# A change to a kernel

A Trainium2 kernel in raw Bass. Each change is traced through the code before it is run; then its result is given, and at the end why.

## The inputs

From the reference program:

~~~python
kernel_name = 'mk_gnn_ffn_d1_gnn_r8_61dbb5'
~~~

The reference program's inputs, by name, type and shape:

~~~text
x: float32 [1250, 512]
src: int32 [41250]
dst: int32 [41250]
L0_gnn_W1: float32 [128, 512]
L0_gnn_b1: float32 [128]
L0_gnn_W2: float32 [64, 128]
L0_gnn_b2: float32 [64]
L0_gnn_Wd1: float32 [128, 64]
L0_gnn_bd1: float32 [128]
L0_gnn_Wd2: float32 [256, 128]
L0_gnn_bd2: float32 [256]
L0_gnn_Wd3: float32 [512, 256]
L0_gnn_bd3: float32 [512]
L0_ffn_expert_weights: float32 [512, 2]
L0_ffn_expert_indices: int32 [512, 2]
L0_ffn_w1: float32 [8, 512, 256]
L0_ffn_w2: float32 [8, 256, 512]
~~~

## The kernel

This version passes the check below. Parts that the changes do not touch are left out, as marked.

~~~python
from contextlib import ExitStack
import concourse.bass as bass
from concourse import mybir
ALU = mybir.AluOpType
ACT = mybir.ActivationFunctionType
AX = mybir.AxisListType
F32 = mybir.dt.float32
BF16 = mybir.dt.bfloat16
FP16 = mybir.dt.float16
F32R = mybir.dt.float32r
I32 = mybir.dt.int32
P = 128
EPS = 1e-5
def ceil_div(a, b):
    return -(-a // b)
def gnn_moe(nc, x, src, dst, W1T, b1, W2T, b2, Wd1T, bd1, Wd2T, bd2, Wd3T, bd3, gate_w, gate_i,
            w1, w2, out):
    N, D = x.shape
    E = src.shape[0]
    HID, LAT = W1T.shape[1], W2T.shape[1]
    DEC1, DEC2 = Wd1T.shape[1], Wd2T.shape[1]
    T, TOPK = gate_w.shape
    NE, _, FF = w1.shape
    KD, KF = D // P, FF // P
    CH = ceil_div(N, P)
    TAIL = N - (CH - 1) * P
    NP = CH * P
    TC = T // P
    GROUP = 2
    WINDOW = 11
    STEP = 16
    COLS = CH * WINDOW
    BATCH = 8
    ROWT = 4
    ROWG = ROWT // GROUP
    BG = BATCH // GROUP
    ROWS = ceil_div(E, ROWT * P)
    TILES = ROWS * ROWT
    GROUPS = TILES // GROUP
    NBATCH = ceil_div(TILES, BATCH)
    WIDE = 40
    WIDE_LAST = 48
    NPW = NP + 24
    SLOTS = 160
    MORE = SLOTS - P
    J = TC * TOPK
    RING = 4
    BUILD_BANKS = 4
    SLOW = 10
    NWIN = ceil_div(NP, SLOW)
    FULL = E // (ROWT * P)
    LEFT = E - FULL * ROWT * P
    NO_SOURCE = 8191
    FULL_BATCHES = NBATCH - 1
    LAST_TILES = TILES - FULL_BATCHES * BATCH
    FIRSTS = ceil_div(E, P)
    assert CH * WIDE_LAST <= 512 and T % P == 0 and ROWS <= P and N + WIDE_LAST <= NPW and NWIN * SLOW == NP and STEP * CH <= 256
    assert RING == BUILD_BANKS and LEFT > 0 and ROWS == FULL + 1 and BATCH == 2 * ROWT and LAST_TILES == ROWT
    EARLY = 8
    PACE = [4 * c - max(0, c - 7) for c in range(CH)]
    TRANSPOSED = [1 + b for b in PACE]
    SQUARED = [2 + b for b in PACE]
    PROJECTED = [3 + b for b in PACE]
    CENTRED = 2
    JUDGED = 6
    ADVANCE = BG * (WINDOW - 1)
    FINAL = [NBATCH - 1 - (NP - WIDE_LAST - P * (c + 1)) // ADVANCE for c in range(CH - 1)]
    COUNTED = [b + BUILD_BANKS - 1 for b in FINAL[0:EARLY]]
    assert FULL_BATCHES % BUILD_BANKS == 0 and JUDGED < PROJECTED[2] < COUNTED[0] and COUNTED[-1] < FULL_BATCHES
    SPANS = [(a, min(512, NP - a)) for a in range(0, NP, 512)]
    CHUNKS = [(a // P, (a + n) // P) for a, n in SPANS]
    assert len(SPANS) == 3 and SPANS[0][1] == T
    ctx = ExitStack()
    with ctx:
        def sb(name, shape, dt=F32):
            return ctx.enter_context(nc.sbuf_tensor(name, shape, dt))
        def sb2(name, shape, dt, second):
            with nc.sbuf_tensor(name, shape, dt) as first:
                pass
            size = first.bytes() // P // 4
            return first, sb(second, [P, size], F32R)
        def sem(name):
            return ctx.enter_context(nc.semaphore(name))
        bank = [ctx.enter_context(nc.psum_tensor(f"bank{i}", [P, 512], F32)) for i in range(8)]
        x_sb = sb("x_sb", [P, CH, D])
        w1t_sb = sb("w1t_sb", [P, KD, HID])
        w1c = sb("w1c", [P, KD, HID + 1])
# ... lines 88 to 115 left out
        W_HI = 3
# ... lines 117 to 122 left out
        RING_LEN = max(RING * BATCH * (P + COLS), 5 * NP + J * SLOTS)
        ring, ring_r = sb2("ring", [P, RING_LEN], BF16, "ring_r")
# ... lines 125 to 132 left out
        H_RAW = 3
# ... lines 134 to 136 left out
        TP = NBATCH * BATCH
# ... lines 138 to 147 left out
        PACKED_BITS = 6
        PACKED = 1 << PACKED_BITS
        WORDS = 1
# ... lines 151 to 154 left out
        NV = 3 * ROWG + 2
        viol = sb("viol", [ROWS, NV])
        NZ = FULL_BATCHES + 3
# ... lines 158 to 164 left out
        zt = xnt_flat[:, NP:2 * NP]
        xg_t = xnt_r[:, 2 * NP:2 * NP + 4 * KD * SLOTS].rearrange("p (b k h t) -> p b k h t", b=2, h=2, k=KD)
        xn2t = xnt_r[:, 2 * NP:2 * NP + KD * T].rearrange("p (k t) -> p k t", k=KD)
        dinv_row = xnt_flat[:, 2 * NP:3 * NP]
        xn = sb("xn", [P, 2, D])
        SWEPT = 4
        sweep = xn[:, :, :].rearrange("p a n -> p (a n)").bitcast(BF16).rearrange("p (i n) -> p i n", i=SWEPT)
        XG = 3
        xg = ring_flat[:, 0:XG * 2 * D].rearrange("p (b h n) -> p b h n", b=XG, h=2)
        hs_raw = ring_flat[:, XG * 2 * D:XG * 2 * D + KF * SLOTS].rearrange("p (k t) -> p k t", k=KF)
        hs_part = ring_flat[:, XG * 2 * D + KF * SLOTS:XG * 2 * D + 2 * KF * SLOTS].rearrange("p (k t) -> p k t", k=KF)
        hs = at2_r[:, 4 * NP:4 * NP + 4 * KF * SLOTS].rearrange("p (b h k t) -> p b h k t", b=2, h=2, k=KF)
        x2_more = at2_flat[:, 3 * NP:3 * NP + 2 * D].rearrange("p (b n) -> p b n", b=2)
        KEPT = 3
        y_out = [at2_flat[:, o:o + 2 * D].rearrange("p (h n) -> p h n", h=2) for o in (0, 2 * D, 8 * D)]
        rank_hot = ring[:, 5 * NP:5 * NP + J * SLOTS].rearrange("p (j n) -> p j n", j=J)
        skey = xn[:, :, :].rearrange("p a n -> p (a n)")[:, 0:3 * TP].rearrange("p (k t) -> p k t", k=3)
        hi_win = ring_flat[:, BATCH * P // 2:BATCH * P // 2 + TP]
        iota_slots = sb("iota_slots", [P, SLOTS], FP16)
        iota_dst = sb("iota_dst", [P, COLS], FP16)
        iota_chunk = sb("iota_chunk", [P, CH], FP16)
        before = sb("before", [P, P], BF16)
        VALUES = 5
# ... lines 188 to 230 left out
        x2_rows = nc.dram_tensor("x2_rows", [T + 1, D], F32).ap()
# ... lines 232 to 322 left out
        s_d3 = sem("s_d3")
        s_x2 = sem("s_x2")
        s_mv2 = sem("s_mv2")
        s_std2 = sem("s_std2")
# ... lines 327 to 344 left out
        s_gathered = [sem(f"s_gathered{i}") for i in range(3)]
        s_xgT = sem("s_xgT")
        s_xg_hi = sem("s_xg_hi")
        s_xg_lo = sem("s_xg_lo")
        s_whi_act = sem("s_whi_act")
        s_up_sp = sem("s_up_sp")
        s_hs_part = sem("s_hs_part")
        s_hs_sum = sem("s_hs_sum")
        s_gelu_sp = sem("s_gelu_sp")
        s_hs_hi = sem("s_hs_hi")
        s_hs_lo = sem("s_hs_lo")
        s_down_sp = sem("s_down_sp")
        s_y = sem("s_y")
        s_y_more = sem("s_y_more")
        s_added = [sem(f"s_added{i}") for i in range(2)]
        s_slots = sem("s_slots")
        s_value = sem("s_value")
        s_up = sem("s_up")
        s_gelu = sem("s_gelu")
        s_hhi = sem("s_hhi")
        s_hlo = sem("s_hlo")
        s_down = sem("s_down")
        s_acc = sem("s_acc")
        s_out = sem("s_out")
        s_out_rest = sem("s_out_rest")
        block = ctx.enter_context(nc.Block())
        NEARLY = 9
        NCONST = 12
        SOON = 16
        PAD_ROW = (ROWS - 1) // 32 * 32
        NWG = 10
        HALF = ceil_div(CH, 2)
        HALVES = [(0, HALF), (HALF, CH)]
        WARM = 9
        SECOND_ROOTS = 4
        H2_BANK = [3, 7, 3]
        D1_BANK = [3, 2, 3]
        D2_BANKS = [(0, 1), (0, 1), (2, 3)]
        def by_tile(of, a, b):
            return of[:, a * ROWT:b * ROWT].rearrange("p (r t) k -> p t r k", t=ROWT)
        def by_row(of, a, b):
            return of[:, 0:TILES].rearrange("p (t r) -> p t r", t=ROWT)[:, :, a:b].unsqueeze(3).to_broadcast(
                [P, ROWT, b - a, 2])
        def is_slow(eng):
            eng.wait_ge(s_slow, 1)
            _, (v,) = nc.values_load_multi_w_load_instructions(
                slow_i[0:1, 0:1], engines=[eng.engine], min_val=0, max_val=1,
                skip_runtime_bounds_check_because="the flag is clamped to 0 and 1 when it is made")
            return v
        def is_path(eng, which):
            eng.wait_ge(s_path, 2)
            _, (v,) = nc.values_load_multi_w_load_instructions(
                path_i[0:1, which:which + 1], engines=[eng.engine], min_val=0, max_val=1,
                skip_runtime_bounds_check_because="the flag is 0 or 1")
            return v
        def weights(e):
            return [ew1[:, e].rearrange("p k n -> p (k n)"), ew2[:, e].rearrange("p k n -> p (k n)")]
        def weights_lo(e):
            return [ew1_r[:, e * w1_len:(e + 1) * w1_len], ew2_r[:, e * w2_len:(e + 1) * w2_len]]
        def weights_hi(e, slots=W_HI):
            place = w_hi[:, e % slots] if e % slots < W_HI else w_hi_more
            return [place[:, 0:w1_len], place[:, w1_len:]]
        def own_blocks(of, width):
            step = width + P
            flat = of[:, :, :].rearrange("p c n -> p (c n)")
            most = flat[:, 0:(CH - 1) * step].rearrange("p (c n) -> p c n", n=step)[:, :, 0:P]
            return most, flat[:, (CH - 1) * step:(CH - 1) * step + P].unsqueeze(1)
        def normal(c):
            return xn[:, c] if c < 2 else x2_more[:, c - 2]
        def load_edges(eng, k, a, loaded):
            eng.dma_start(edges[0:FULL, k, :],
                          a[0:FULL * rowlen].rearrange("(r e) -> r e", e=rowlen)).then_inc(loaded, 16)
            eng.dma_start(edges[FULL:ROWS, k, 0:LEFT],
                          a[FULL * rowlen:E].rearrange("(a e) -> a e", a=1)).then_inc(loaded, 16)
        @block.sync
        def _(sp):
            sp.wait_ge(s_edge_pad, 1)
            load_edges(sp, 0, src, s_src)
            sp.wait_ge(s_edge_pad, 3)
            sp.dma_start(next_first[0:ROWS - 1, :],
                         dst[rowlen:(ROWS - 1) * rowlen + 1:rowlen].rearrange("(r a) -> r a", a=1),
                         allow_slow_non_contiguous=True).then_inc(s_next, 16)
            for c in range(CH):
                n = P if c < CH - 1 else TAIL
                if n < P:
                    sp.wait_ge(s_xpad, 1)
                sp.dma_start(x_sb[0:n, c, :], x[c * P:c * P + n, :]).then_inc(s_x[c], 16)
                if c == 2:
                    sp.dma_start(w1t_sb[:, :, :], W1T.rearrange("(k p) n -> p k n", p=P)).then_inc(s_w1, 16)
            sp.dma_start(w2t_sb[:, :], W2T).then_inc(s_wg, 16)
            for k in range(2):
                sp.dma_start(wd1t_sb[k * LAT:(k + 1) * LAT, :], Wd1T).then_inc(s_wg, 16)
            sp.dma_start(wd2t_sb[:, :], Wd2T).then_inc(s_wg, 16)
            sp.dma_start(wd3t_sb[:, :, :], Wd3T.rearrange("(k p) n -> p k n", p=P)).then_inc(s_wg, 16)
            sp.dma_start(b1_sb[:, :], b1.rearrange("(p a) -> p a", a=1)).then_inc(s_wg, 16)
            sp.dma_start(bd1_sb[:, :], bd1.rearrange("(p a) -> p a", a=1)).then_inc(s_wg, 16)
            sp.dma_start(bd2_sb[:, :], bd2).then_inc(s_wg, 16)
            sp.dma_start(bd3_sb[:, :], bd3.rearrange("(a n) -> a n", a=1).to_broadcast([P, D])).then_inc(s_wg, 16)
            sp.wait_ge(s_const, NCONST)
            sp.dma_start(b2_sb[0:LAT, :], b2.rearrange("(p a) -> p a", a=1)).then_inc(s_wg, 16)
            sp.dma_start(gw_sb[:, :, :], gate_w.rearrange("(c p) k -> p c k", p=P)).then_inc(s_gates, 16)
            sp.dma_start(gi_sb[:, :, :], gate_i.rearrange("(c p) k -> p c k", p=P)).then_inc(s_gates, 16)
            for e in range(NE):
                sp.dma_start(ew1[:, e], w1[e].rearrange("(k p) n -> p k n", p=P)).then_inc(s_ew, 16)
                sp.dma_start(ew2[:, e], w2[e].rearrange("(k p) n -> p k n", p=P)).then_inc(s_ew, 16)
            sp.dma_start(x2_rows[T:T + 1, :].rearrange("a (p n) -> (a p) n", n=8),
                         zeros_bf[0:D // 8, 0:16].bitcast(F32)).then_inc(s_x2_stored, 16)
            def store_rest(first):
                for c in range(first, CH):
                    n = P if c < CH - 1 else TAIL
                    sp.wait_ge(s_x2, c + 1)
                    sp.dma_start(out[c * P:c * P + n, :], x_sb[0:n, c, :]).then_inc(s_out_rest, 16)
            dense = is_path(sp, 0)
            with sp.If(dense != 0):
                store_rest(TC)
                for c in range(TC):
                    sp.wait_ge(s_acc, TC * (NE - 1) + c + 1)
                    sp.dma_start(out[c * P:(c + 1) * P, :], x_sb[:, c, :]).then_inc(s_out, 16)
                sp.wait_ge(s_out_rest, 16 * (CH - TC))
                sp.wait_ge(s_out, 16 * TC)
            sparse = is_path(sp, 1)
            with sp.If(sparse != 0):
                for i, rows in enumerate((xn, x2_more)):
                    sp.wait_ge(s_xn2_more if i else s_xn2, 2)
                    sp.dma_start(x2_rows[2 * i * P:2 * (i + 1) * P, :].rearrange("(c p) n -> p c n", p=P),
                                 rows[:, :, :]).then_inc(s_x2_stored, 16)
                sp.wait_ge(s_gathered[XG - 1], 32)
                store_rest(0)
                sp.wait_ge(s_out_rest, 16 * CH)
                for i in range(2):
                    sp.wait_ge(s_added[i], 32 * NE // 2)
        @block.gpsimd
        def _(pool):
            nc.gpsimd.memset(ident_bf[:, :], 0.0).then_inc(s_early, 1)
            nc.gpsimd.memset(zeros_bf[:, :], 0.0).then_inc(s_early, 1)
            nc.gpsimd.memset(ones_bf[:, :], 1.0).then_inc(s_early, 1)
            pool.wait_ge(s_early, 3)
            nc.gpsimd.affine_select(out=ident_bf[:, :], in_=ident_bf[:, :], compare_op=ALU.not_equal, fill=1.0, base=0,
                                    pattern=[[-1, P]], channel_multiplier=1).then_inc(s_early, 1)
            nc.gpsimd.iota(iota_slots[:, :], pattern=[[1, SLOTS]], base=0, channel_multiplier=0,
                           allow_small_or_imprecise_dtypes=True).then_inc(s_early, 1)
            nc.gpsimd.iota(iota_dst[:, :], pattern=[[STEP, CH], [1, WINDOW]], base=0, channel_multiplier=0,
                           allow_small_or_imprecise_dtypes=True).then_inc(s_early, 1)
            nc.gpsimd.iota(iota_chunk[:, :], pattern=[[STEP, CH]], base=0, channel_multiplier=0,
                           allow_small_or_imprecise_dtypes=True).then_inc(s_early, 1)
            nc.gpsimd.iota(lowest[:, :], pattern=[[ADVANCE, NBATCH]], base=NP - WIDE_LAST - ADVANCE * (NBATCH - 1),
                           channel_multiplier=0, allow_small_or_imprecise_dtypes=True).then_inc(s_early, 1)
            nc.gpsimd.memset(one[:, :], 1.0).then_inc(s_early, 1)
            nc.gpsimd.memset(ident[:, :], 0.0).then_inc(s_const, 1)
            nc.gpsimd.memset(w1c[:, :, HID], 1.0).then_inc(s_const, 1)
            nc.gpsimd.memset(x_sb[:, CH - 1, :], 0.0).then_inc(s_xpad, 1)
            pool.wait_ge(s_const, 2)
            nc.gpsimd.affine_select(out=ident[:, :], in_=ident[:, :], compare_op=ALU.not_equal, fill=1.0, base=0,
                                    pattern=[[-1, P]], channel_multiplier=1).then_inc(s_const, 1)
            nc.gpsimd.memset(eps[:, :], EPS).then_inc(s_const, 1)
            pool.wait_ge(s_last_f, 2)
            nc.gpsimd.tensor_tensor(viol[:, 0:ROWG], last_f[:, 0:ROWG], first_f[:, 0:ROWG], ALU.subtract).then_inc(s_viol, 1)
            nc.gpsimd.tensor_tensor(viol[:, ROWG:2 * ROWG], first_f[:, 1:ROWG + 1], first_f[:, 0:ROWG],
                                    ALU.subtract).then_inc(s_viol, 1)
            nc.gpsimd.tensor_tensor(viol[:, 2 * ROWG:3 * ROWG], last_f[:, 0:ROWG], first_f[:, 1:ROWG + 1],
                                    ALU.subtract).then_inc(s_viol, 1)
            nc.gpsimd.tensor_tensor(viol[:, 3 * ROWG:3 * ROWG + 1], last_f[:, ROWG:], first_f[:, ROWG:],
                                    ALU.subtract).then_inc(s_viol, 1)
            pool.wait_ge(s_viol, 4)
            nc.gpsimd.tensor_scalar(viol[:, 0:2 * ROWG], viol[:, 0:2 * ROWG], float(WINDOW - 1), None,
                                    ALU.is_gt).then_inc(s_viol, 1)
            nc.gpsimd.tensor_scalar(viol[:, 2 * ROWG:3 * ROWG], viol[:, 2 * ROWG:3 * ROWG], 0.0, None,
                                    ALU.is_gt).then_inc(s_viol, 1)
            nc.gpsimd.tensor_scalar(viol[:, 3 * ROWG:3 * ROWG + 1], viol[:, 3 * ROWG:3 * ROWG + 1], 0.0, None,
                                    ALU.is_ge).then_inc(s_viol, 1)
            pool.wait_ge(s_shift, 1)
            nc.gpsimd.tensor_scalar(first_viol[:, 0:FULL_BATCHES], shift[:, BG - 1:FULL_BATCHES * BG:BG],
                                    float(WIDE - WINDOW), None, ALU.is_gt).then_inc(s_first_viol, 1)
# ... lines 518 to 528 left out
            nc.gpsimd.iota(value[:, :, 1].rearrange("p (c k) -> p c k", k=TOPK), pattern=[[P, TC], [0, TOPK]], base=0,
                           channel_multiplier=0, allow_small_or_imprecise_dtypes=True).then_inc(s_const, 1)
            nc.gpsimd.iota(slot_no[:, :, :].rearrange("p i (a b) -> p i a b", b=2), pattern=[[P, 2], [0, NE // 2], [SLOTS, 2]],
                           base=0, channel_multiplier=1, allow_small_or_imprecise_dtypes=True).then_inc(s_const, 1)
            nc.gpsimd.memset(slot[:, 1], 0.0).then_inc(s_const, 1)
            nc.gpsimd.memset(chosen2[:, J], 0.0).then_inc(s_const, 1)
            nc.gpsimd.affine_select(out=before[:, :], in_=ones_bf[:, :], compare_op=ALU.is_gt, fill=0.0, base=0,
                                    pattern=[[1, P]], channel_multiplier=-1).then_inc(s_const, 1)
            nc.gpsimd.memset(b2_sb[:, :], 0.0).then_inc(s_const, 1)
            pool.wait_ge(s_agg1, len(SPANS))
            nc.gpsimd.memset(part3[:, :, LAT:], 0.0).then_inc(s_q2_pad, 1)
            dense, sparse = is_path(pool, 0), is_path(pool, 1)
            pool.wait_ge(s_ew, 16 * 2 * NE)
            pool.wait_ge(s_agg2, len(SPANS))
            for e in range(2):
                for w, hi in zip(weights(e), weights_hi(e)):
                    nc.gpsimd.tensor_copy(hi, w).then_inc(s_whi, 1)
            with pool.If(sparse != 0):
                def gather(e):
                    if e >= XG:
                        pool.wait_ge(s_xgT, 2 * (e - XG + 1))
                    nc.gpsimd.indirect_dma_start(xg[:, e % XG, 0], None, x2_rows,
                                                 bass.IndirectOffsetOnAxis(from_i[:, 0, e:e + 1].bitcast(mybir.dt.uint32), 0)
                                                 ).then_inc(s_gathered[e % XG], 16)
                    nc.gpsimd.indirect_dma_start(xg[0:MORE, e % XG, 1], None, x2_rows,
                                                 bass.IndirectOffsetOnAxis(from_i[0:MORE, 1, e:e + 1].bitcast(mybir.dt.uint32), 0)
                                                 ).then_inc(s_gathered[e % XG], 16)
                def add_to_tokens(e):
                    for i, n, ready, earlier in ((0, P, s_y, e - 2), (1, MORE, s_y_more, e - 1)):
                        if earlier >= 0:
                            pool.wait_ge(s_added[earlier % 2], 32 * (earlier // 2 + 1))
                        pool.wait_ge(ready, e + 1)
                        nc.gpsimd.indirect_dma_start(out,
                                                     bass.IndirectOffsetOnAxis(to_i[0:n, i, e:e + 1].bitcast(mybir.dt.uint32), 0),
                                                     y_out[e % KEPT][0:n, i], None, compute_op=ALU.add
                                                     ).then_inc(s_added[e % 2], 16)
                pool.wait_ge(s_from_i, 1)
                pool.wait_ge(s_x2_stored, 16 * 3)
                for e in range(XG + 2):
                    gather(e)
                pool.wait_ge(s_to_i, 1)
                pool.wait_ge(s_out_rest, 16 * CH)
                for e in range(NE):
                    add_to_tokens(e)
                    if e + XG + 2 < NE:
                        gather(e + XG + 2)
            with pool.If(dense != 0):
                for e in range(2, NE):
                    if e >= W_HI:
                        pool.wait_ge(s_down, TC * (e - W_HI + 1))
                    for w, hi in zip(weights(e), weights_hi(e)):
                        nc.gpsimd.tensor_copy(hi, w).then_inc(s_whi, 1)
        @block.vector
        def _(dve):
            chain = [0]
            def link(ins):
                chain[0] += 1
                ins.then_inc(s_dve, 1)
                dve.wait_ge(s_dve, chain[0])
            v = nc.vector
            v.memset(edges[PAD_ROW:ROWS, 0, LEFT:], NO_SOURCE).then_inc(s_edge_pad, 1)
            v.memset(edges[PAD_ROW:ROWS, 1, LEFT:], N).then_inc(s_edge_pad, 1)
            v.memset(next_first[PAD_ROW:ROWS, :], N + 1).then_inc(s_edge_pad, 1)
            v.memset(firsts[:, GROUPS:], N).then_inc(s_first_pad, 1)
            v.memset(key2[:, TILES:TP], -1.0)
            v.memset(lo2[:, TILES:TP], 0.0)
            i_src, i_dst = edges[:, 0, :], edges[:, 1, :]
            dve.wait_ge(s_src, 32)
            v.tensor_scalar(hi_row, i_src, 0x1F80, 3, ALU.bitwise_and, ALU.logical_shift_right).then_inc(s_hi_row, 1)
            dve.wait_ge(s_dst, 32)
            v.tensor_copy(first_f[:, 0:ROWG], i_dst[:, 0:rowlen:glen]).then_inc(s_first_f, 1)
            dve.wait_ge(s_hi_row, 1)
# ... lines 601 to 605 left out
            def keep_keys(a, b):
                return v.tensor_copy(by_tile(key2, a, b), by_row(bank[3], a, b))
            def one_hots(slot, lo, key, tiles=BATCH):
                for hot, of, n, lanes in ((hot_src, lo, P, iota_slots), (hot_dst, key, COLS, iota_dst)):
                    last = v.tensor_tensor(hot[:, slot, 0:tiles].rearrange("p t (n a) -> p t n a", a=2),
                                           lanes[:, 0:n].rearrange("p (n a) -> p n a", a=2).unsqueeze(1)
                                           .to_broadcast([P, tiles, n // 2, 2]),
                                           of.unsqueeze(2).to_broadcast([P, tiles, n // 2, 2]),
                                           ALU.is_equal)
                return last
# ... lines 616 to 637 left out
            for b in range(NBATCH):
                if b >= RING - 1:
                    dve.wait_ge(s_summed, b - RING + 2)
                t0 = b * BATCH
                tiles = BATCH if b < FULL_BATCHES else LAST_TILES
                one_hots(b % RING, lo2[:, t0:t0 + tiles], key2[:, t0:t0 + tiles], tiles).then_inc(s_ready, 1)
                if b == 0:
# ... lines 645 to 682 left out
                    def again(ins):
                        turn[0] += 1
                        ins.then_inc(s_gen_dve, 1)
                        dve.wait_ge(s_gen_dve, w * steps + turn[0])
# ... lines 687 to 715 left out
            def add_own(blocks):
                n = blocks.shape[1]
                return v.tensor_tensor(blocks, blocks, ident_bf[:, :].unsqueeze(1).to_broadcast([P, n, P]), ALU.add)
            dve.wait_ge(s_hsb, CH)
            dve.wait_ge(s_square, CH)
            link(v.scalar_tensor_tensor(mean_off[:, :], h_sb[:, :, HID], 1.0 / D, x_sb[:, :, 0], ALU.mult, ALU.subtract))
            link(v.tensor_tensor(mean_off[:, :], mean_off[:, :], mean_off[:, :], ALU.mult))
            link(v.scalar_tensor_tensor(var[:, :], square[:, :], 1.0 / D, mean_off[:, :], ALU.mult, ALU.subtract))
            def degree_roots(a, b, of):
                link(v.tensor_scalar(deg_std[:, 0, a:b], of[:, a:b], 1.0, None, ALU.add))
                v.scalar_tensor_tensor(deg_std[:, 1, a:b], var[:, a:b], EPS, deg_std[:, 0, a:b], ALU.add,
                                       ALU.mult).then_inc(s_deg_var, 1)
            def invert(i, a, b):
                dve.wait_ge(s_deg_std, i + 1)
                v.reciprocal(inv[:, :, a:b], deg_std[:, :, a:b]).then_inc(s_dinv, 1)
# ... lines 731 to 778 left out
            def route(ins):
                routed[0] += 1
                ins.then_inc(s_route, 1)
                dve.wait_ge(s_route, routed[0])
# ... lines 783 to 789 left out
            v.tensor_reduce(load[:, 1:2], loads[:, 0], AX.X, ALU.max)
            route(v.scalar_tensor_tensor(rank[:, :], late_j, float(SLOTS - 1), rank2[:, :, 0], ALU.mult, ALU.add))
            route(v.tensor_tensor(rank[:, :], rank[:, :], rank2[:, :, 1], ALU.subtract))
            for j in range(J):
                v.tensor_scalar(rank_hot[:, j], iota_slots[:, :], rank[:, j:j + 1], None, ALU.is_equal).then_inc(s_rank_hot, 1)
            route(v.tensor_scalar(load[:, 2:3], load[:, 0:1], float(MORE), None, ALU.is_gt))
            route(v.scalar_tensor_tensor(load[:, 3:4], load[:, 1:2], float(SLOTS), load[:, 2:3], ALU.is_gt, ALU.max))
            v.tensor_copy(path_i[:, 0:1], load[0:1, 3:4]).then_inc(s_path, 1)
            v.tensor_scalar(path_i[:, 1:2], load[0:1, 3:4], 0.0, None, ALU.is_equal).then_inc(s_path, 1)
            g2 = h_sb[:, :, 0:LAT]
            def scale_sum1(i):
                a, n = SPANS[i]
                dve.wait_ge(s_dinv_row, i + 1)
                dve.wait_ge(s_agg1, i + 1)
                v.tensor_tensor(h1t[:, a:a + n], bank[4 + i][:, 0:n], dinv_row[:, a:a + n], ALU.mult).then_inc(s_agg1s, 1)
            def scale_h2(i):
                a, b = CHUNKS[i]
                dve.wait_ge(s_h2, i + 1)
                v.tensor_tensor(g2[:, a:b], bank[H2_BANK[i]][:, 0:(b - a) * LAT].rearrange("p (c n) -> p c n", n=LAT),
                                dinv_col[:, a:b].unsqueeze(2).to_broadcast([P, b - a, LAT]), ALU.mult).then_inc(s_g2, 1)
            def rest_h2(i):
                a, b = CHUNKS[i]
                dve.wait_ge(s_g2, i + 1)
                dve.wait_ge(s_q0, i + 1)
                v.tensor_tensor(rest2[:, a:b], g2[:, a:b], part2[:, a:b, 0:LAT], ALU.subtract).then_inc(s_q0r, 1)
            def third_h2(i):
                a, b = CHUNKS[i]
                dve.wait_ge(s_q0r, i + 1)
                dve.wait_ge(s_q1, i + 1)
                v.tensor_tensor(part3[:, a:b, 0:LAT], rest2[:, a:b], part2[:, a:b, LAT:2 * LAT], ALU.subtract).then_inc(s_q2, 1)
            def add_bias(a, b):
                dve.wait_ge(s_wg, 16 * NWG)
                for c in range(a, b):
                    v.tensor_tensor(x_sb[:, c], x_sb[:, c], bd3_sb[:, :], ALU.add).then_inc(s_xb, 1)
            add_bias(0, TC)
            scale_sum1(0)
# ... lines 826 to 859 left out
            def weights_rest(e):
                dve.wait_ge(s_whi, 2 * (e + 1))
                second_parts(e)
            def second_parts(e, slots=W_HI, only=None):
                for i, (w, hi, lo) in enumerate(zip(weights(e), weights_hi(e, slots), weights_lo(e))):
                    if only is not None and i != only:
                        continue
                    v.tensor_tensor(lo, w, hi.bitcast(F32), ALU.subtract).then_inc(s_wlo, 1)
            def hidden_rest(i):
                e, k = divmod(i, KF)
                dve.wait_ge(s_hhi, i + 1)
                v.tensor_tensor(hidden[:, e % 2, 1, k], h_raw[:, i % H_RAW], hidden[:, e % 2, 0, k].bitcast(F32),
                                ALU.subtract).then_inc(s_hlo, 1)
            def tokens_rest(c):
                dve.wait_ge(s_xn2t, c + 1)
                v.tensor_tensor(xn2t_lo[:, :, c * P:(c + 1) * P], bank[2 + c % 2][:, :].rearrange("p (k n) -> p k n", k=KD),
                                xn2t[:, :, c * P:(c + 1) * P].bitcast(F32), ALU.subtract).then_inc(s_xn2l, 1)
            def sum_rows(c):
                dve.wait_ge(s_xb, c + 1)
                dve.wait_ge(s_d3, c + 1)
                v.tensor_tensor(x_sb[:, c], x_sb[:, c], bank[4 + c % 4][:, 0:D], ALU.add).then_inc(s_x2, 1)
            for c in range(CH - 1):
                sum_rows(c)
                if c < TC:
                    dve.wait_ge(s_x2, c + 1)
                    link(v.bn_stats(stats[:, c], x_sb[:, c]))
                    ins = v.bn_aggr(mv[:, c], stats[:, c])
                    if c % 2:
# ... lines 888 to 894 left out
                if c == TC - 1:
                    dve.wait_ge(s_rstd2, 2)
                    for t in range(2, TC):
                        v.tensor_scalar(normal(t), x_sb[:, t], rstd[:, 0, t:t + 1], rstd[:, 1, t:t + 1], ALU.mult,
                                        ALU.add).then_inc(s_xn2_more, 1)
                if c == TC + 1:
# ... lines 901 to 903 left out
            with dve.If(sparse != 0):
                def gathered_rest(e):
                    for i in range(2):
                        dve.wait_ge(s_xg_hi, 2 * e + i + 1)
                        v.tensor_tensor(xg_t[:, e % 2, 2 * i:2 * i + 2, 1],
                                        bank[i][:, 0:2 * SLOTS].rearrange("p (k t) -> p k t", k=2),
                                        xg_t[:, e % 2, 2 * i:2 * i + 2, 0].bitcast(F32), ALU.subtract).then_inc(s_xg_lo, 1)
                def sum_hidden(e):
                    if e >= 1:
                        dve.wait_ge(s_hs_hi, e)
                        dve.wait_ge(s_hs_lo, e)
                    for m in range(KF):
                        dve.wait_ge(s_hs_part, KF * e + m + 1)
                        v.tensor_tensor(hs_raw[:, m], bank[2 + m][:, 0:SLOTS], hs_part[:, m],
                                        ALU.add).then_inc(s_hs_sum, 1)
                def keep_results(e):
                    dve.wait_ge(s_down_sp, 2 * e + 1)
                    if e >= KEPT:
                        dve.wait_ge(s_added[(e - KEPT) % 2], 32 * ((e - KEPT) // 2 + 1))
                    v.tensor_scalar(y_out[e % KEPT][:, 0], bank[4 + 2 * (e % 2)][:, 0:D], slot_weight[:, 0, e:e + 1], None,
                                    ALU.mult).then_inc(s_y, 1)
# ... lines 925 to 970 left out
        def _(act):
# ... lines 972 to 975 left out
            def keep_sources(a, b):
                nc.scalar.copy(by_tile(lo2, a, b), by_row(bank[2], a, b)).then_inc(s_lo, 1)
# ... lines 978 to 990 left out
            def sum_squares(c):
                act.wait_ge(s_x[c], 16)
                if c < SWEPT:
                    act.wait_ge(s_fallen, 1)
                else:
                    act.wait_ge(s_square, c - SWEPT + 1)
                nc.scalar.activation(sweep[:, c % SWEPT], x_sb[:, c], ACT.Square, bias=x_sb[:, c, 0:1], scale=-1.0,
                                     accum_out=square[:, c:c + 1]).then_inc(s_square, 1)
            def keep_transposed(c):
                act.wait_ge(s_xnT, c + 1)
                nc.scalar.copy(xnt[:, :, c * P:(c + 1) * P],
                               bank[4 + c % 2][:, :].rearrange("p (k n) -> p k n", k=KD)).then_inc(s_xnt, 1)
            def keep_h(c):
                act.wait_ge(s_h, c + 1)
                nc.scalar.copy(h_sb[:, c], bank[6][:, 0:HID + 1]).then_inc(s_hsb, 1)
            def columns(b, n, wide=WIDE):
                return nc.values_load_multi_w_load_instructions(
                    column_i[0:1, bass.ds(b, n)], engines=[act.engine], min_val=0, max_val=NPW - wide,
                    skip_runtime_bounds_check_because="columns are kept in the matrix when they are made")[1]
            def place(b, j, column, wide=WIDE):
                act.wait_ge(s_summed, b + 1)
                if not (isinstance(b, int) and b == 0):
                    act.wait_ge(s_placed, b)
                nc.scalar.copy(at[:, :, bass.ds(column, wide)],
                               bank[j][:, 0:CH * wide].rearrange("p (c n) -> p c n", c=CH)).then_inc(s_placed, 1)
# ... lines 1016 to 1039 left out
            def take_roots(i, a, b):
                act.wait_ge(s_deg_var, i + 1)
                nc.scalar.activation(deg_std[:, :, a:b], deg_std[:, :, a:b], ACT.Sqrt).then_inc(s_deg_std, 1)
# ... lines 1043 to 1057 left out
            def finish_h1(i):
                a, n = SPANS[i]
                act.wait_ge(s_agg1s, i + 1)
                nc.scalar.activation(h1t[:, a:a + n], h1t[:, a:a + n], ACT.Relu, bias=b1_sb[:, :]).then_inc(s_h1t, 1)
            def first_h2(i):
                a, b = CHUNKS[i]
                act.wait_ge(s_g2, i + 1)
                nc.scalar.copy(part2[:, a:b, 0:LAT], h_sb[:, a:b, 0:LAT]).then_inc(s_q0, 1)
            def second_h2(i):
                a, b = CHUNKS[i]
                act.wait_ge(s_q0r, i + 1)
                nc.scalar.copy(part2[:, a:b, LAT:2 * LAT], rest2[:, a:b]).then_inc(s_q1, 1)
# ... lines 1070 to 1078 left out
            def finish_z(i):
                a, n = SPANS[i]
                act.wait_ge(s_agg2s, i + 1)
                nc.scalar.activation(zt[:, a:a + n], zt[:, a:a + n], ACT.Identity, bias=b2_sb[:, :]).then_inc(s_zt, 1)
            def finish_y1(i):
                a, n = SPANS[i]
                act.wait_ge(s_d1, i + 1)
                nc.scalar.activation(y1t[:, a:a + n], bank[D1_BANK[i]][:, 0:n], ACT.Relu, bias=bd1_sb[:, :]).then_inc(s_y1, 1)
            def finish_y2(i):
                a, n = SPANS[i]
                for k in range(2):
                    act.wait_ge(s_d2, 2 * i + k + 1)
                    nc.scalar.activation(y2t[:, k, a:a + n], bank[D2_BANKS[i][k]][:, 0:n], ACT.Relu,
                                     bias=bd2_sb[:, k:k + 1]).then_inc(s_y2, 1)
            def normalise_tokens(c):
                nc.scalar.activation(normal(c), x_sb[:, c], ACT.Identity, scale=rstd[:, 0, c:c + 1],
                                     bias=rstd[:, 1, c:c + 1]).then_inc(s_xn2, 1)
            def keep_tokens(c):
                act.wait_ge(s_xn2T, c + 1)
                nc.scalar.copy(xn2t[:, :, c * P:(c + 1) * P],
                               bank[2 + c % 2][:, :].rearrange("p (k n) -> p k n", k=KD)).then_inc(s_xn2t, 1)
# ... lines 1100 to 1106 left out
            def take_deviations(i):
                act.wait_ge(s_mv2, i + 1)
                nc.scalar.activation(rstd[:, 1, 2 * i:2 * i + 2], mv[:, 2 * i:2 * i + 2, 1], ACT.Sqrt,
                                     bias=eps[:, :]).then_inc(s_std2, 1)
# ... lines 1111 to 1119 left out
            with act.If(sparse != 0):
                def keep_gathered(e):
                    if e >= 2:
                        act.wait_ge(s_up_sp, KF * (e - 1))
                    for i in range(2):
                        act.wait_ge(s_xgT, 2 * e + i + 1)
                        nc.scalar.copy(xg_t[:, e % 2, 2 * i:2 * i + 2, 0],
                                       bank[i][:, 0:2 * SLOTS].rearrange("p (k t) -> p k t", k=2)).then_inc(s_xg_hi, 1)
                def first_parts(e):
                    if e >= W_HI + 1:
                        act.wait_ge(s_down_sp, 2 * (e - W_HI))
                    for w, hi in zip(weights(e), weights_hi(e, W_HI + 1)):
                        nc.scalar.copy(hi, w).then_inc(s_whi_act, 1)
                def keep_part(e):
                    for m in range(KF):
                        act.wait_ge(s_up_sp, KF * e + m + 1)
                        if e >= 1:
                            act.wait_ge(s_hs_sum, KF * (e - 1) + m + 1)
                        nc.scalar.copy(hs_part[:, m], bank[2 + m][:, SLOTS:2 * SLOTS]).then_inc(s_hs_part, 1)
                def keep_more_results(e):
                    act.wait_ge(s_down_sp, 2 * e + 2)
                    if e >= KEPT:
                        act.wait_ge(s_added[(e - KEPT) % 2], 32 * ((e - KEPT) // 2 + 1))
                    nc.scalar.activation(y_out[e % KEPT][0:MORE, 1], bank[5 + 2 * (e % 2)][0:MORE, 0:D], ACT.Copy,
                                         scale=slot_weight[0:MORE, 1, e:e + 1]).then_inc(s_y_more, 1)
# ... lines 1145 to 1150 left out
                for e in range(NE):
# ... lines 1152 to 1154 left out
                    if e >= 2:
                        act.wait_ge(s_down_sp, 2 * (e - 1))
                    nc.scalar.copy(hs[:, e % 2, 0], hs_raw).then_inc(s_hs_hi, 1)
                    if e >= 1:
# ... lines 1159 to 1181 left out
        def _(pe):
# ... lines 1183 to 1205 left out
            def column_sums():
                pe.wait_ge(s_w1, 16)
                for k in range(KD):
                    last = mm(bank[7][:, 0:HID], one[:, 0:1].to_broadcast([P, P]), w1t_sb[:, k],
                              start=(k == 0), stop=(k == KD - 1))
                last.then_inc(s_colsum, 1)
            def sum_violations():
                pe.wait_ge(s_viol, 7)
                pe.wait_ge(s_fallen, 1)
                pe.wait_ge(s_w1c, 1)
                mm(bank[7][0:1, 256:256 + NV], one[0:ROWS, :], viol[:, :], start=True, stop=True).then_inc(s_violT, 1)
            def transpose_features(c):
                pe.wait_ge(s_x[c], 16)
                if c == CH - 1:
                    pe.wait_ge(s_xpad, 1)
                if c >= 2:
                    pe.wait_ge(s_xnt, c - 1)
                for k in range(KD):
                    last = nc.tensor.transpose(bank[4 + c % 2][:, k * P:(k + 1) * P], x_sb[:, c, k * P:(k + 1) * P], ident[:, :])
                last.then_inc(s_xnT, 1)
            def project(c):
                if c == 0:
                    pe.wait_ge(s_w1c, 1)
                pe.wait_ge(s_xnt, c + 1)
                pe.wait_ge(s_hsb, c)
                for k in range(KD):
                    last = mm(bank[6][:, 0:HID + 1], xnt[:, k, c * P:(c + 1) * P], w1c[:, k],
                              start=(k == 0), stop=(k == KD - 1))
                last.then_inc(s_h, 1)
            def packed_shifts(b, n):
                return nc.values_load_multi_w_load_instructions(
                    shift_i[0:1, bass.ds(b * WORDS, n)], engines=[pe.engine], min_val=0, max_val=PACKED ** (BG - 1) - 1,
                    skip_runtime_bounds_check_because="shifts are kept in the window when they are made")[1]
# ... lines 1239 to 1261 left out
            def degrees(counts, c):
                for s in range(CH):
                    last = mm(bank[7][:, c:c + 1], counts[:, s, c * P:(c + 1) * P], ones_bf[:, 0:1],
                              start=(s == 0), stop=(s == CH - 1))
                return last
            def more_degrees(sums, counts, c):
                for s in range(CH):
                    last = mm(sums[:, bass.ds(c, 1)], counts[:, s, bass.ds(c * P, P)], ones_bf[:, 0:1],
                              start=False, stop=(s == CH - 1), skip_group_check=True)
                return last
            def clear_degrees(sums, a, b):
                mm(sums[:, a:b], ident_bf[:, :], zeros_bf[:, a:b], start=True, stop=True)
# ... lines 1274 to 1329 left out
            def spread_dinv():
                for i, (a, b) in enumerate(CHUNKS):
                    for c in range(a, b):
                        last = mm(bank[i][:, (c - a) * P:(c - a + 1) * P], dinv_col[:, c:c + 1].to_broadcast([P, P]), ident[:, :],
                                  start=True, stop=True)
                    last.then_inc(s_dinvT, 1)
            def neighbours(parts, wait_part, done, after_span, after_first=None):
                last_k = len(parts) - 1
                def add(k, s, spans):
                    for i in spans:
                        a, n = SPANS[i]
                        last = mm(bank[4 + i][:, 0:n], parts[k][:, s], at[:, s, a:a + n],
                                  start=(k == 0 and s == 0), stop=(k == last_k and s == CH - 1))
                    return last
# ... lines 1344 to 1365 left out
            def wait_part1(k, s):
                if k == 0:
                    pe.wait_ge(s_own, 1 if s < EARLY else 3)
                    pe.wait_ge(s_p0, s + 1)
                else:
                    pe.wait_ge(s_p1 if k == 1 else s_p2, 1 if s < HALF else 2)
            def product_h2(i):
                a, b = CHUNKS[i]
                pe.wait_ge(s_h1t, i + 1)
                if i == 2:
                    pe.wait_ge(s_g2, 1)
                for c in range(a, b):
                    last = mm(bank[H2_BANK[i]][:, (c - a) * LAT:(c - a + 1) * LAT], h1t[:, c * P:(c + 1) * P], w2t_sb[:, :],
                              start=True, stop=True)
                last.then_inc(s_h2, 1)
            def rank_assignments():
                pe.wait_ge(s_chosen, 1)
                wide = 2 * NE
                mm(bank[7][:, 0:(J + 1) * wide], before[:, :], chosen2[:, :, :, :].rearrange("p j h e -> p (j h e)"),
                   start=True, stop=False)
                for j in range(J):
                    last = mm(bank[7][:, (j + 1) * wide:(J + 1) * wide].rearrange("p (a e) -> p a e", e=wide), ones_bf[:, :],
                              chosen2[:, j].rearrange("p h e -> p (h e)").unsqueeze(1).to_broadcast([P, J - j, wide]),
                              start=False, stop=(j == J - 1))
                last.then_inc(s_ranks, 1)
            def spread_and_rank():
                spread_dinv()
                rank_assignments()
            def rows_of_slots():
                pe.wait_ge(s_rank_hot, J)
                pe.wait_ge(s_value, 1)
                for a, b, at_col in ((0, P, 0), (P, SLOTS, VALUES * NE)):
                    for j in range(J):
                        last = mm(bank[0][0:b - a, at_col:at_col + VALUES * NE], rank_hot[:, j, a:b],
                                  chosen_value[:, j].rearrange("p v e -> p (v e)"), start=(j == 0), stop=(j == J - 1))
                last.then_inc(s_rows_sum, 1)
# ... lines 1402 to 1408 left out
            def wait_part2(k, s):
                span = s * P // 512
                if k == 0:
                    pe.wait_ge(s_q1, span + 1)
                else:
                    pe.wait_ge(s_q2, span + 1)
                    pe.wait_ge(s_q2_pad, 1)
            def decode1(i):
                a, n = SPANS[i]
                pe.wait_ge(s_zt, i + 1)
                if i == 2:
                    pe.wait_ge(s_y1, 1)
                mm(bank[D1_BANK[i]][:, 0:n], wd1t_sb[:, :], zt[:, a:a + n], start=True, stop=True).then_inc(s_d1, 1)
            def decode2(i):
                a, n = SPANS[i]
                pe.wait_ge(s_y1, i + 1)
                for k in range(2):
                    if i == 1:
                        pe.wait_ge(s_y2, k + 1)
                    mm(bank[D2_BANKS[i][k]][:, 0:n], wd2t_sb[:, k * P:(k + 1) * P], y1t[:, a:a + n], start=True,
                       stop=True).then_inc(s_d2, 1)
            def decode3(c):
                pe.wait_ge(s_y2, 2 * (c * P // 512) + 2)
                if c == 0:
                    pe.wait_ge(s_agg2s, len(SPANS))
                if c >= 4:
                    pe.wait_ge(s_x2, c - 3)
                for k in range(2):
                    last = mm(bank[4 + c % 4][:, 0:D], y2t[:, k, c * P:(c + 1) * P], wd3t_sb[:, k], start=(k == 0), stop=(k == 1))
                last.then_inc(s_d3, 1)
            def transpose_tokens(c):
                pe.wait_ge(s_xn2 if c < 2 else s_xn2_more, c % 2 + 1)
                if c < 2:
                    pe.wait_ge(s_y2, 6)
                else:
                    pe.wait_ge(s_xn2l, c - 1)
                for k in range(KD):
                    last = nc.tensor.transpose(bank[2 + c % 2][:, k * P:(k + 1) * P], normal(c)[:, k * P:(k + 1) * P], ident[:, :])
                last.then_inc(s_xn2T, 1)
            neighbours([part2, part3], wait_part2, s_agg2, lambda i: decode1(0) if i == 1 else None)
            decode2(0)
            decode1(1)
# ... lines 1451 to 1457 left out
            def product(acc, lhs, rhs, cuts):
                passes = [(k, a, b) for k in range(cuts) for a, b in ((0, 0), (0, 1), (1, 0))]
                for i, (k, a, b) in enumerate(passes):
                    last = mm(acc, lhs(a, k), rhs(b, k), start=(i == 0), stop=(i == len(passes) - 1))
                return last
            with pe.If(sparse != 0):
                def transpose_gathered(e):
                    pe.wait_ge(s_gathered[e % XG], 32 * (e // XG + 1))
                    for i in range(2):
                        if e >= 1:
                            pe.wait_ge(s_xg_lo, 2 * (e - 1) + i + 1)
                        for k in range(2 * i, 2 * i + 2):
                            o = (k - 2 * i) * SLOTS
                            nc.tensor.transpose(bank[i][:, o:o + P], xg[:, e % XG, 0, k * P:(k + 1) * P], ident[:, :])
                            last = nc.tensor.transpose(bank[i][:, o + P:o + SLOTS], xg[0:MORE, e % XG, 1, k * P:(k + 1) * P],
                                                       ident[0:MORE, 0:MORE])
                        last.then_inc(s_xgT, 1)
                def up_slots(e):
                    w1_hi = weights_hi(e, W_HI + 1)[0].rearrange("p (k n) -> p k n", k=KD)
                    pe.wait_ge(s_wlo, 2 * (e + 1))
                    pe.wait_ge(s_xg_lo, 2 * (e + 1))
                    for m in range(KF):
# ... lines 1480 to 1485 left out
                        for k in range(KD):
                            last = mm(acc[:, 0:SLOTS], w1_lo[:, e, k, m * P:(m + 1) * P], xg_t[:, e % 2, k, 0],
                                      start=False, stop=(k == KD - 1))
                        last.then_inc(s_up_sp, 1)
                def down_slots(e):
                    w2_hi = weights_hi(e, W_HI + 1)[1].rearrange("p (k n) -> p k n", k=KF)
                    pe.wait_ge(s_hs_lo, e + 1)
                    for i, (a, b) in enumerate(((0, P), (P, SLOTS))):
                        if e >= 2:
                            pe.wait_ge(s_y_more if i else s_y, e - 1)
                        product(bank[4 + 2 * (e % 2) + i][0:b - a, 0:D], lambda h, k: hs[:, e % 2, h, k, a:b],
                                lambda h, k: (w2_lo[:, e] if h else w2_hi)[:, k], KF).then_inc(s_down_sp, 1)
                transpose_gathered(0)
                decode3(CH - 1)
                transpose_gathered(1)
                up_slots(0)
                for e in range(NE):
# ... lines 1503 to 1506 left out
                    if e == 0:
                        pe.wait_ge(s_x2, CH)
                    down_slots(e)
            with pe.If(dense != 0):
# ... lines 1511 to 1513 left out
                pe.wait_ge(s_xn2l, TC)
                pe.wait_ge(s_x2, CH)
                def up(e):
                    w1_hi = weights_hi(e)[0].rearrange("p (k n) -> p k n", k=KD)
                    pe.wait_ge(s_wlo, 2 * (e + 1))
                    for m in range(KF):
                        i = KF * e + m
                        if i >= 4:
                            pe.wait_ge(s_gelu, i - 3)
                        product(bank[i % 4][:, 0:T], lambda a, k: (w1_lo[:, e] if a else w1_hi)[:, k, m * P:(m + 1) * P],
                                lambda b, k: (xn2t_lo if b else xn2t)[:, k], KD).then_inc(s_up, 1)
                up(0)
                for e in range(NE):
# ... lines 1527 to 1530 left out
                    for c in range(TC):
# ... lines 1532 to 1534 left out
                        product(bank[4 + i % 4][:, 0:D], lambda a, k: hidden[:, e % 2, a, k, c * P:(c + 1) * P],
                                lambda b, k: (w2_lo[:, e] if b else w2_hi)[:, k], KF).then_inc(s_down, 1)
def kernel(x, src, dst, L0_gnn_W1, L0_gnn_b1, L0_gnn_W2, L0_gnn_b2, L0_gnn_Wd1, L0_gnn_bd1, L0_gnn_Wd2,
           L0_gnn_bd2, L0_gnn_Wd3, L0_gnn_bd3, L0_ffn_expert_weights, L0_ffn_expert_indices, L0_ffn_w1,
# ... lines 1539 to 1551 left out
    for name, a in given.items():
        a = np.ascontiguousarray(a)
        arrays[f"in_{name}"] = a
        args[name] = nc.dram_tensor(f"in_{name}", a.shape, mybir.dt.from_np(a.dtype), kind="ExternalInput").ap()
    out = nc.dram_tensor("out", arrays["in_x"].shape, F32, kind="ExternalOutput").ap()
# ... lines 1557 to 1560 left out
~~~

## The check

Each version is built for the chip and then run in the instruction-level simulator with its race detector on. The run must end, and the outputs must be finite and agree with the reference within bounds. A version can fail by a data race, a semaphore race, a deadlock, NaN or inf, wrong values, a read of memory that it has not written, or a refusal by the build. The simulator fills memory that was never written with NaN and refuses most reads of bytes that still belong to an earlier tile.

## Change 1, to the kernel above

~~~diff
--- before.py
+++ after.py
@@ -376,6 +376,7 @@
         HALF = ceil_div(CH, 2)
         HALVES = [(0, HALF), (HALF, CH)]
         WARM = 9
+        REACHED = ceil_div(T + 2 * SLOTS, P)
         SECOND_ROOTS = 4
         H2_BANK = [3, 7, 3]
         D1_BANK = [3, 2, 3]
@@ -449,14 +450,14 @@
                 sp.dma_start(ew2[:, e], w2[e].rearrange("(k p) n -> p k n", p=P)).then_inc(s_ew, 16)
             sp.dma_start(x2_rows[T:T + 1, :].rearrange("a (p n) -> (a p) n", n=8),
                          zeros_bf[0:D // 8, 0:16].bitcast(F32)).then_inc(s_x2_stored, 16)
-            def store_rest(first):
-                for c in range(first, CH):
-                    n = P if c < CH - 1 else TAIL
-                    sp.wait_ge(s_x2, c + 1)
-                    sp.dma_start(out[c * P:c * P + n, :], x_sb[0:n, c, :]).then_inc(s_out_rest, 16)
+            def store(c, stored):
+                n = P if c < CH - 1 else TAIL
+                sp.dma_start(out[c * P:c * P + n, :], x_sb[0:n, c, :]).then_inc(stored, 16)
             dense = is_path(sp, 0)
             with sp.If(dense != 0):
-                store_rest(TC)
+                for c in range(TC, CH):
+                    sp.wait_ge(s_x2, c + 1)
+                    store(c, s_out_rest)
                 for c in range(TC):
                     sp.wait_ge(s_acc, TC * (NE - 1) + c + 1)
                     sp.dma_start(out[c * P:(c + 1) * P, :], x_sb[:, c, :]).then_inc(s_out, 16)
@@ -469,8 +470,21 @@
                     sp.dma_start(x2_rows[2 * i * P:2 * (i + 1) * P, :].rearrange("(c p) n -> p c n", p=P),
                                  rows[:, :, :]).then_inc(s_x2_stored, 16)
                 sp.wait_ge(s_gathered[XG - 1], 32)
-                store_rest(0)
-                sp.wait_ge(s_out_rest, 16 * CH)
+                sp.wait_ge(s_x2, TC)
+                store(0, s_out)
+                store(1, s_out)
+                sp.wait_ge(s_xgT, 4)
+                store(2, s_out)
+                for c in range(TC - 1, REACHED):
+                    sp.wait_ge(s_x2, c + 1)
+                    sp.wait_ge(s_up_sp, c - TC + 2)
+                    store(c, s_out)
+                for c in range(REACHED, CH):
+                    sp.wait_ge(s_x2, c + 1)
+                    sp.wait_ge(s_down_sp, 2 * (c - REACHED + 1))
+                    store(c, s_out_rest)
+                sp.wait_ge(s_out, 16 * REACHED)
+                sp.wait_ge(s_out_rest, 16 * (CH - REACHED))
                 for i in range(2):
                     sp.wait_ge(s_added[i], 32 * NE // 2)
         @block.gpsimd
@@ -558,7 +572,7 @@
                         if earlier >= 0:
                             pool.wait_ge(s_added[earlier % 2], 32 * (earlier // 2 + 1))
                         pool.wait_ge(ready, e + 1)
-                        nc.gpsimd.indirect_dma_start(out,
+                        nc.gpsimd.indirect_dma_start(out[0:T + 2 * SLOTS, :],
                                                      bass.IndirectOffsetOnAxis(to_i[0:n, i, e:e + 1].bitcast(mybir.dt.uint32), 0),
                                                      y_out[e % KEPT][0:n, i], None, compute_op=ALU.add
                                                      ).then_inc(s_added[e % 2], 16)
@@ -567,7 +581,7 @@
                 for e in range(XG + 2):
                     gather(e)
                 pool.wait_ge(s_to_i, 1)
-                pool.wait_ge(s_out_rest, 16 * CH)
+                pool.wait_ge(s_out, 16 * REACHED)
                 for e in range(NE):
                     add_to_tokens(e)
                     if e + XG + 2 < NE:
~~~

### Trace

1. The hunks, in order.
- The constants gain `REACHED = ceil_div(T + 2 * SLOTS, P)`.
- SP: `store_rest` becomes `store(c, stored)`. The dense branch keeps its stores of chunks TC..CH-1 on `s_out_rest`.
- SP sparse: the stores of `x_sb` to `out` now use two semaphores, `s_out` for the first REACHED chunks and `s_out_rest` for the others. New waits are on `s_xgT`, `s_up_sp` and `s_down_sp`, and the closing waits change.
- Pool: the scatter target is `out[0:T + 2 * SLOTS, :]`.
- Pool: the wait before the scatters is `s_out` at `16 * REACHED` in place of `s_out_rest` at `16 * CH`.

2. The numbers. `NWIN * SLOW == NP` with NP a multiple of 128 makes NP a multiple of 640. Three spans of at most 512 require 1024 < NP <= 1536, so NP = 1280 and CH = 10. `SPANS[0][1] == T` gives T = 512 and TC = 4. SLOTS is 160, so T + 2 * SLOTS = 832 and REACHED = ceil(6.5) = 7. N is above 1152 because chunk 9 is not empty, so a slice of 832 rows lies within `out`. The name is defined beside WARM, before the engine functions, and its inputs are defined earlier.

3. Semaphore totals in the sparse branch. `s_out` is raised by chunks 0, 1, 2, then `range(TC - 1, REACHED)` = 3, 4, 5, 6. That is seven stores, 112 = 16 * 7. `s_out_rest` is raised by 7, 8, 9, giving 48 = 16 * (10 - 7). Every chunk is stored once. The Trainium skill's DMA page says only the full sum shows that DMAs sharing a semaphore have landed. Pool's wait for 112 and SP's waits for 112 and 48 are full sums, so a partial completion cannot meet them.

4. Does the dense branch disturb `s_out`? There it receives TC = 4 stores and is awaited at 64, with `s_out_rest` at 16 * 6 = 96. `path_i` entry 0 is `load[3]` and entry 1 is its `is_equal` to 0.0, so only one branch runs. The counts never mix.

5. Is `x_sb` complete before each store? The old loop waited for `s_x2` at c + 1. The new code waits for TC = 4 before chunks 0, 1 and 2. For chunk 3 it waits for 4, for chunk 6 for 7, for chunk 9 for 10. `sum_rows(c)` is the printed source of `s_x2`, in order of c on the vector queue, one increment per addition. The level 4 covers chunks 0 to 3. The printed sparse code writes no `x_sb` after these sums, so reading it later is harmless.

6. Do the new waits close a cycle? First, `s_xgT` at 4 needs `transpose_gathered(0)` and `(1)`. Those need gathers 0 and 1, which need `s_x2_stored` at 48. SP issues both remaining `x2_rows` stores before this wait, and the third was issued before the branches. PE has `decode3(CH - 1)` between the transposes; it needs `s_x2` at 6, which comes from the vector engine and from no output store.

7. Next, chunks 3, 4, 5, 6 wait for `s_up_sp` at 1, 2, 3, 4. The bank[2 + m] accumulators use KF banks below bank 4, so KF is at most 2. With KF = 2 the fourth increment ends `up_slots(1)`; with KF = 1 it would end `up_slots(3)`. The gathers 0 to 4 are all issued by Pool before its `s_out` wait: `for e in range(XG + 2)`. Gather 3 waits for `s_xgT` 2, gather 4 for 4. So inputs up to expert 4 exist without any scatter. Could result processing hold PE back? `down_slots(2)` waits for `s_y` at 1, produced by `keep_results(0)`, which has no `s_added` wait. `s_added` is first awaited for e = 3, after `s_down_sp` 7. Even `up_slots(3)` waits, as printed, for `s_wlo` and `s_xg_lo` and not for `s_added`. `up_slots` and the PE loop are partly left out, so their inner order is not judged. No printed edge from `s_out` leads back to these values.

8. Chunks 7, 8, 9 wait for `s_down_sp` at 2, 4, 6, the ends of `down_slots` 0, 1, 2. `down_slots(0)` waits for `s_x2` at CH, which the output stores do not feed. SP has already issued all seven reached stores, so Pool can pass its own wait meanwhile. NE is at least 5, since `gather(4)` is unconditional and indexes `from_i` by expert, so a count of 6 is reachable.

9. Can the wait on `s_gathered[XG - 1]` at 32 be met by another expert's increments? The next user of that semaphore is gather 5, issued after Pool's `s_out` 112. SP raises that only after passing the gathered wait. The order survives the swapped semaphore.

10. Which rows do the scatters touch? They now run beside the stores of chunks 7 to 9, rows 896 and up. The declared target ends at row 831. Chunk 6 covers rows 768 to 895 and belongs to the 112. Thus store and scatter regions are disjoint, or ordered when they meet. The race warned of for accumulating DMAs, a plain write landing between read and write, needs shared bytes.

11. Can an index reach 832? The arithmetic of `to_i` is left out. `slot_no` is i * 128 + p + 160 * (e % 2), from `[[P, 2], [0, NE // 2], [SLOTS, 2]]`. The second scatter uses only `0:MORE`, p <= 31, so the greatest used value is 128 + 31 + 160 = 319. A spare destination of T plus that number is at most 831, exactly within the slice. Token rows are below 512. A target computed otherwise would be visible only in unseen lines; the printed geometry matches the bound.

12. Is the sliced operand legal? It begins at row 0, keeps row pitch D and keeps the offset axis, so each index addresses the same bytes as before. It is still DRAM, and accumulation is issued from GpSimd, which the DMA page requires.

13. What did removing the 160-count order besides `out`? It implied that SP had read all of `x_sb`. The scatters read `y_out` in `at2`, and later gathers write `xg` in the ring; neither is `x_sb`. At the end, SP waits for both output semaphores and for `s_added`, so the run does not finish with stores outstanding.

14. Forecast: a pass. The riskiest new access is the store of chunks 7 to 9 while accumulating scatters run. It is closed by `out[0:T + 2 * SLOTS, :]` ending at row 831 and by `sp.dma_start` for those chunks starting at row 896. The residual doubt is the left-out `to_i` arithmetic and the partly hidden PE loop.

Verdict before the run: it passes the check (chance of passing: 90 in 100).

### Result

The version passed the check. It also gave the right result on a Trainium2 chip.

## Why change 1 passed

A near version failed with a data race:

~~~text
RaceCondition: Single-core race (core 0)
WRITE(out) without proper synchronization with prior op WRITE(out) that updates s_added0 to 32, but this WRITE only waited on s_added0 >= 0. Both are SDMA packets (numbered per (queue, engine) ring, over the whole run, in the order their producers registered them): prior is packet #11 on SWDGE queue 0 (qPoolDynamic) engine 0; current is packets on HWDGE queue of SP (qSPDynamicHW) engines 0,1,2,3,4,5,6,7,8,9,10,11,12,13,14,15 (#50 on engine 0): different DMA queues, and nothing but a waited semaphore orders packets across queues. Remedy: wait the earlier DMA's semaphore before issuing the later [cut]
[cut]
~~~

From that version to this one:

~~~diff
--- before.py
+++ after.py
@@ -377,4 +377,5 @@
         HALVES = [(0, HALF), (HALF, CH)]
         WARM = 9
+        REACHED = ceil_div(T + 2 * SLOTS, P)
         SECOND_ROOTS = 4
         H2_BANK = [3, 7, 3]
@@ -475,12 +476,14 @@
                 sp.wait_ge(s_xgT, 4)
                 store(2, s_out)
-                sp.wait_ge(s_up_sp, 1)
-                store(3, s_out)
-                for c in range(TC, CH):
+                for c in range(TC - 1, REACHED):
                     sp.wait_ge(s_x2, c + 1)
-                    sp.wait_ge(s_down_sp, 2 * (c - TC + 1))
+                    sp.wait_ge(s_up_sp, c - TC + 2)
+                    store(c, s_out)
+                for c in range(REACHED, CH):
+                    sp.wait_ge(s_x2, c + 1)
+                    sp.wait_ge(s_down_sp, 2 * (c - REACHED + 1))
                     store(c, s_out_rest)
-                sp.wait_ge(s_out, 16 * TC)
-                sp.wait_ge(s_out_rest, 16 * (CH - TC))
+                sp.wait_ge(s_out, 16 * REACHED)
+                sp.wait_ge(s_out_rest, 16 * (CH - REACHED))
                 for i in range(2):
                     sp.wait_ge(s_added[i], 32 * NE // 2)
@@ -570,5 +573,5 @@
                             pool.wait_ge(s_added[earlier % 2], 32 * (earlier // 2 + 1))
                         pool.wait_ge(ready, e + 1)
-                        nc.gpsimd.indirect_dma_start(out,
+                        nc.gpsimd.indirect_dma_start(out[0:T + 2 * SLOTS, :],
                                                      bass.IndirectOffsetOnAxis(to_i[0:n, i, e:e + 1].bitcast(mybir.dt.uint32), 0),
                                                      y_out[e % KEPT][0:n, i], None, compute_op=ALU.add
@@ -579,5 +582,5 @@
                     gather(e)
                 pool.wait_ge(s_to_i, 1)
-                pool.wait_ge(s_out, 16 * TC)
+                pool.wait_ge(s_out, 16 * REACHED)
                 for e in range(NE):
                     add_to_tokens(e)
~~~

The easiest break is an output store running beside the accumulating scatters. T = 512 and SLOTS = 160, so the scatters are confined to 832 rows by `out[0:T + 2 * SLOTS, :]`. REACHED = 7 makes `pool.wait_ge(s_out, 16 * REACHED)` cover chunks 0 to 6, rows 0 to 895. Chunks 7 to 9 start at row 896 and need no order against the scatters.

In the near version Pool waited only for `16 * TC`, four stores, and scattered into the whole of `out`. Chunks 4 to 9 were counted on `s_out_rest`, which Pool did not await. The message names a Pool-queue write to `out` that brings `s_added0` to 32, and an SP-queue write that waited for none of it. It does not name the chunk. By bytes, chunks 4 to 6 can meet the spare rows 512 to 831.

The deciding rule comes from the message and the Trainium skill's DMA page: only a waited completion semaphore orders a store on the SP queue before a later DMA on another queue. The page adds that a plain write landing inside an accumulate's read and write can be lost. Whether the narrower slice alone, or the longer wait alone, would pass is not run.

The trace in hindsight. The forecast was right. Step 10 decided it: the scatter slice ends at row 831, the unawaited stores begin at row 896, and chunk 6 is inside the awaited 112. Steps 3 and 9 hold too: seven stores make 112, three make 48, and gather 5 comes only after that wait. Step 11 rested on the left-out `to_i` arithmetic, and steps 7 and 8 on a partly hidden PE loop; the run settles for its inputs that no deadlock arises and no race is reported, and the chip result was right. The trace named no second fault. It did not say that chunks 4 to 6 are the ones the spare rows make dangerous.

To carry over. When a scatter's wait is narrowed to some of the plain stores of the same DRAM tensor, bound the scatter's rows, spare rows included, and check that every store not awaited starts past that bound and that the operand's slice says so.
